# A change to a kernel

A Trainium2 kernel in raw Bass. Each change is traced through the code before it is run; then its result is given, and at the end why.

## The inputs

From the reference program:

~~~python
kernel_name = 'mk_prb_d2_jaxref_r8_c255a3'
~~~

The reference program's inputs, by name, type and shape:

~~~text
L0_attn_hidden_states: float32 [2, 1024, 256]
L0_attn_Wq: float32 [256, 256]
L0_attn_Wk: float32 [256, 256]
L0_attn_Wv: float32 [256, 256]
L0_attn_Wo: float32 [256, 256]
L0_attn_bank_weights: float32 [16, 4]
L0_attn_memories: float32 [4, 16, 16, 16]
L0_attn_memory_norms: float32 [4, 16, 16]
L0_ffn_w_gating: float32 [2, 256, 1024]
L0_ffn_w_linear: float32 [1024, 256]
L1_attn_wq: float32 [256, 3072]
L1_attn_wkv_a: float32 [256, 128]
L1_attn_wkv_b: float32 [64, 4096]
L1_attn_wo: float32 [2048, 256]
L1_attn_kv_norm_w: float32 [64]
L1_ffn_W_router: float32 [256, 8]
L1_ffn_W_gate: float32 [256, 688]
L1_ffn_W_up: float32 [256, 688]
L1_ffn_W_down: float32 [688, 256]
L1_ffn_sA_gate: float32 [256, 8]
L1_ffn_sB_gate: float32 [8, 688]
L1_ffn_sA_up: float32 [256, 8]
L1_ffn_sB_up: float32 [8, 688]
L1_ffn_sA_down: float32 [688, 8]
L1_ffn_sB_down: float32 [8, 256]
L1_ffn_A_gate: float32 [8, 256, 8]
L1_ffn_B_gate: float32 [8, 8, 688]
L1_ffn_A_up: float32 [8, 256, 8]
L1_ffn_B_up: float32 [8, 8, 688]
L1_ffn_A_down: float32 [8, 688, 8]
L1_ffn_B_down: float32 [8, 8, 256]
L1_ffn_expert_bias: float32 [8]
~~~

## The kernel

This version passes the check below. Parts that the changes do not touch are left out, as marked.

~~~python
import concourse.bass as bass
from concourse import mybir
from contextlib import ExitStack
B, T, D = 2, 1024, 256
H0, D0, NB = 16, 16, 4
HID = 1024
H, NOPE, ROPE, VD, KVR = 16, 128, 64, 128, 64
E, RANK, DFF = 8, 8, 688
CH = 512
NC = T // CH
TPC = CH // 128
# ... lines 12 to 17 stand in the diff
RING = 4
LAG = 3
ROWS_SLOT = (1, 5)
GELU_C, GELU_S = 0.044677734375, 0.796875
C_ID, C_MASK, C_SEL = 0, 128, 256
# ... lines 23 to 27 left out
def fused_two_layers(nc, x_in, const_in, wq0_in, wo0_in, mem_in, mnorm_in, mrow_in, bw_in, bwself_in,
# ... lines 29 to 33 left out
    with ctx:
        def sb(name, shape, dt=fp32):
            return ctx.enter_context(nc.sbuf_tensor(name, shape, dt))
        def sem(name):
            return ctx.enter_context(nc.semaphore(name))
        xg = sb("xg", [128, NC, TPC, D])
# ... lines 40 to 49 left out
        wq0 = sb("wq0", [128, KD, D])
        wo0 = sb("wo0", [128, KD, D])
# ... lines 52 to 59 left out
        wl8 = sb("wl8", [128, HID // 128, D], fp8)
        WQH = sb("WQH", [128, KD, H, 128], bf16)
        WQL = sb("WQL", [128, KD, H, 128], bf16)
        GH = sb("GH", [128, H // 2, D], bf16)
        GL = sb("GL", [128, H // 2, D], bf16)
        KVH = sb("KVH", [128, KD, 128], bf16)
# ... lines 66 to 81 stand in the diff
        LAT = sb("LAT", [128, T // 128, 130], bf16)
        XH = sb("XH", [128, KD, CH], bf16)
        XL = sb("XL", [128, KD, CH], bf16)
        nhalf = sb("nhalf", [128, TPC])
        linv = sb("linv", [128, TPC])
# ... lines 87 to 96 left out
        class Cut:
            def __init__(self):
                self.at = 0
            def take(self, words, dt=fp32):
                a = arena[:, self.at:self.at + words]
                self.at += words
                assert self.at <= ARENA, self.at
                return a if dt == fp32 else a.bitcast(dt)
        cut = Cut()
        r_gu = cut.take(KD * 2 * DFF).rearrange("p (k g d) -> p k g d", k=KD, g=2)
        r_wd = cut.take(NM * D).rearrange("p (m d) -> p m d", m=NM)
        r_lora = cut.take(DFF + D)
        r_bgu = cut.take(DFF)
        r_ad = cut.take(NM * 64).rearrange("p (m d) -> p m d", m=NM)
        r_bd = cut.take(D)
        r_kva = cut.take(KD * 128).rearrange("p (k d) -> p k d", k=KD)
        r_wkT = cut.take(H * 64).rearrange("p (h d) -> p h d", h=H)
        assert cut.at <= H * CH
        cut = Cut()
        QTH = cut.take(H * CH // 2, bf16).rearrange("p (h n) -> p h n", h=H)
        QTL = cut.take(H * CH // 2, bf16).rearrange("p (h n) -> p h n", h=H)
# ... lines 118 to 120 left out
        PH = cut.take(6 * CH // 2, bf16).rearrange("p (b n) -> p b n", b=6)
        PL = cut.take(6 * CH // 2, bf16).rearrange("p (b n) -> p b n", b=6)
        cv = cut.take(TPC * 66).rearrange("p (t c) -> p t c", t=TPC)
        ctok = cut.take(TPC * 128).rearrange("p (t c) -> p t c", t=TPC)
        cut = Cut()
        cut.at = H * CH
        ex = cut.take(KD * CH).rearrange("p (k n) -> p k n", k=KD)
        sig = cut.take(KD * CH).rearrange("p (k n) -> p k n", k=KD)
        sn = cut.take(4 * CH).rearrange("p (b n) -> p b n", b=4)
        rnorm = cut.take(CH // 2)
        rsplit = cut.take(CH // 2, bf16)
        r_wg = arena[:, cut.at:cut.at + 2 * KD * HID].rearrange("p (k g d) -> p k g d", k=KD, g=2)
        gcp = cut.take(4 * CH, bf16).rearrange("p (b g n) -> p b g n", b=4, g=2)
        ucp = cut.take(4 * CH, bf16).rearrange("p (b g n) -> p b g n", b=4, g=2)
        inner = cut.take(2 * CH, bf16).rearrange("p (b g n) -> p b g n", b=2, g=2)
        tanhg = cut.take(2 * CH, bf16).rearrange("p (b g n) -> p b g n", b=2, g=2)
        r_wl = arena[:, cut.at:cut.at + 8 * D].rearrange("p (k d) -> p k d", k=8)
        act8 = cut.take(8 * CH // 4, fp8).rearrange("p (k n) -> p k n", k=8)
        combT = cut.take(KD * CH).rearrange("p (k n) -> p k n", k=KD)
        fb = cut.take(TPC * D // 2, bf16).rearrange("p (t d) -> p t d", t=TPC)
        xq8 = cut.take(KD * CH // 4, fp8).rearrange("p (k n) -> p k n", k=KD)
        l0_low = cut.at
        xn = cut.take(TPC * D).rearrange("p (t d) -> p t d", t=TPC)
        xnT = cut.take(KD * CH).rearrange("p (k n) -> p k n", k=KD)
        r_wqT = cut.take(H * D).rearrange("p (h d) -> p h d", h=H)
        cut = Cut()
# ... lines 147 to 154 left out
        ZH = cut.take(CH // 2, bf16)
        ZL = cut.take(CH // 2, bf16)
# ... lines 157 to 161 left out
        kss = cut.take(TPC)
        knr = cut.take(TPC)
        tt = cut.take(2 * CH).rearrange("p (b n) -> p b n", b=2)
        a1 = cut.take(2 * CH).rearrange("p (b n) -> p b n", b=2)
        hf = cut.take(2 * CH).rearrange("p (b n) -> p b n", b=2)
# ... lines 167 to 174 stand in the diff
        assert cut.at <= l0_low
        ps = ctx.enter_context(nc.psum_tensor("ps", [128, 8, 512], fp32))
        def token_major(bank, t):
            return ps[:, bank + t // 2, (t % 2) * 256:(t % 2) * 256 + D]
        def token_major_all(bank):
            return ps[:, bank:bank + 2, :].rearrange("p b (t d) -> p (b t) d", t=2)
        loads = ["ident", "const", "small", "wq0", "l0", "wg", "wl", "lora", "gu", "wd", "tail", "kva", "wq", "late"]
        ld = {n: sem("loaded_" + n) for n in loads}
        x_loaded = [sem(f"x_loaded{c}") for c in range(NC)]
        sums_ready = sem("sums_ready")
        prep_mm = sem("prep_mm")
        prep_sum = sem("prep_sum")
        prep_hi = sem("prep_hi")
        prep_lo = sem("prep_lo")
        prep_small = sem("prep_small")
        prep_link = sem("prep_link")
        wq_hi = sem("wq_hi")
        wq_lo = sem("wq_lo")
        wqr_hi = sem("wqr_hi")
        g_hi = sem("g_hi")
        g_lo = sem("g_lo")
# ... lines 196 to 201 stand in the diff
        combT_ready y0_ready y1_ready y1_added fb_ready ra_ready th_ready kvc_ready kvs_ready kss_ready knr_ready ktok_ready
        kT_ready kth_ready ktl_ready xaw_ready xawT_ready zh_ready zl_ready m_ready tt_ready hf_ready hh_ready hs_ready
        z_ready zw_ready z2T_ready z2h_ready z2l_ready y2_ready
        qp_ready qn_ready qc_ready qr_ready qrope_parts qt_ready qth_ready qtl_ready
        rough_ready max_ready nm_ready maxd_ready st_ready ph_ready pl_ready pv_done
        cv_ready linv_ready ctok_ready ct_ready cth_ready ctl_ready
        o_ready out_added""".split()
        S = {n: sem(n) for n in names}
        stored = sem("stored")
# ... lines 211 to 215 left out
        def unit_columns(c, u):
            return slice(min(at for _, _, at in UNITS[c][u]), CH)
# ... lines 218 to 225 left out
            return (3 if final else 7) if c else (2 if final else 3)
        GU, WD, WQ, G = 0, 4, 4 + NM // 2, 8 + NM // 2
        def prep_bank(i):
            if i < WD:
                return ps[:, 0:2, :].rearrange("p b n -> p (b n)")
# ... lines 231 to 236 stand in the diff
            return i // TPC, i % TPC
        def first_unit(i, units):
            return [i - 7] if 0 <= i - 7 < units else []
        def row(c):
            return slice(c * CH, (c + 1) * CH)
        @block.sync
        def _(sp):
            def load(dst, src, name):
                sp.dma_start(dst, src).then_inc(ld[name], 16)
# ... lines 246 to 256 left out
            load(r_gu.rearrange("p k g n -> p k (g n)"), wgu_in.rearrange("(k p) g n -> p k (g n)", p=128), "gu")
            load(r_wd[:, 0:NM - 1, :], wd_in[0:(NM - 1) * 128, :].rearrange("(m p) n -> p m n", p=128), "wd")
            load(r_wd[0:FM[-1][1], NM - 1, :], wd_in[(NM - 1) * 128:DFF, :], "wd")
            load(r_kva, wkva_in.rearrange("(k p) n -> p k n", p=128), "tail")
            load(r_bgu, bgu_in, "tail")
            load(r_ad[:, 0:NM - 1, :], ad_in[0:(NM - 1) * 128, :].rearrange("(m p) n -> p m n", p=128), "tail")
            load(r_ad[0:FM[-1][1], NM - 1, :], ad_in[(NM - 1) * 128:DFF, :], "tail")
            load(r_bd[0:64, :], bd_in, "tail")
# ... lines 265 to 277 left out
                    sp.dma_start(out_rows(b, c), xg[:, c]).then_inc(stored, 16)
                    if b + 1 < B:
                        sp.wait_ge(stored, 16 * (b * NC + c + 1))
                        sp.dma_start(xg[:, c], x_rows(b + 1, c)).then_inc(x_loaded[c], 16)
            sp.wait_ge(stored, 16 * B * NC)
# ... lines 283 to 288 stand in the diff
                    ts = slice(2 * g, 2 * g + 2)
                    pool.wait_ge(S["var_ready"], (n * 2 + l) * 2 + g + 1)
                    nc.gpsimd.tensor_tensor(rstd[:, ts], ve[:, ts], nhalf[:, ts], ALU.pow) \
                        .then_inc(S["rstd_ready"], 1)
            def split_small():
                w = FM[-1][1]
# ... lines 295 to 301 stand in the diff
                pool.wait_ge(prep_link, len(pairs))
                for high, low, full in pairs:
                    nc.gpsimd.tensor_tensor(low, full, high, ALU.subtract).then_inc(prep_small, 1)
            def prep_low(i):
# ... lines 306 to 313 stand in the diff
                    last.then_inc(prep_lo, 1)
            row_scales(0, 0)
            split_small()
            for i in range(WQ):
                prep_low(i)
# ... lines 319 to 375 left out
        def _(act):
            def load(dst, src, name):
                act.dma_start(dst, src).then_inc(ld[name], 16)
# ... lines 379 to 385 left out
            nc.scalar.activation(bsm[:, 4:8], bw[:, :], ACT.Exp, bias=bsm[:, 0:1]).then_inc(prep_act, 1)
            nc.scalar.activation(bsm[:, 8:9], bwself[:, :], ACT.Exp, bias=bsm[:, 0:1]).then_inc(prep_act, 1)
            def prep_high(i):
                if i < WQ:
# ... lines 390 to 398 stand in the diff
                    k, hh = (i - WQ) // 2, (i - WQ) % 2
                    act.wait_ge(prep_mm, i + 1)
                    nc.scalar.activation(WQH[:, k, 8 * hh:8 * hh + 8, 0:64],
                                         prep_bank(i).rearrange("p (h d) -> p h d", h=8), ACT.Copy, scale=SCALE) \
                        .then_inc(wq_hi, 1)
                else:
                    j = i - G
                    act.wait_ge(prep_mm, i + 1)
                    nc.scalar.copy(GH[:, 2 * j:2 * j + 2, :], prep_bank(i).rearrange("p (h d) -> p h d", h=2)) \
                        .then_inc(g_hi, 1)
            def rope_high(k):
                act.wait_ge(ld["late"], 48)
                nc.scalar.activation(WQH[:, k, :, 64:128], r_wqr[:, k], ACT.Copy, scale=SCALE).then_inc(wqr_hi, 1)
            def layer0(n):
                act.wait_ge(S["xT_ready"], 2 * n + 1)
                nc.scalar.copy(xnT, ps[:, 6:8, :]).then_inc(S["xnT_ready"], 1)
# ... lines 415 to 417 left out
                def copies(q):
                    i = n * 4 + q
                    act.wait_ge(S["gu_ready"], i + 1)
                    nc.scalar.copy(gcp[:, q], ps[:, 2:4, :]).then_inc(S["gate_copied"], 1)
                    nc.scalar.copy(ucp[:, q], ps[:, 4:6, :]).then_inc(S["up_copied"], 1)
# ... lines 423 to 446 left out
                nc.scalar.copy(combT, ps[:, 6:8, :]).then_inc(S["combT_ready"], 1)
# ... lines 448 to 452 left out
                for g in range(2):
                    act.wait_ge(S["y0_ready"], 2 * n + g + 1)
                    nc.scalar.copy(fb[:, 2 * g:2 * g + 2], ps[:, 6 + g, :].rearrange("p (t d) -> p t d", t=2)) \
                        .then_inc(S["fb_ready"], 1)
                prep(WQ + 2, WQ + 3)
            def layer1(n):
                b, c = n // NC, n % NC
                act.wait_ge(S["xT_ready"], 2 * n + 2)
                nc.scalar.copy(xnT, ps[:, 6:8, :]).then_inc(S["xnT_ready"], 1)
                act.wait_ge(S["ra_ready"], n + 1)
                nc.scalar.activation(th, token_major_all(0)[:, :, 0:E], ACT.Tanh, scale=0.5) \
                    .then_inc(S["th_ready"], 1)
                act.wait_ge(S["kvc_ready"], n + 1)
                nc.scalar.copy(kvs, ps[:, 6, :].rearrange("p (t c) -> p t c", t=TPC)).then_inc(S["kvs_ready"], 1)
# ... lines 467 to 480 stand in the diff
                gate_tanh(1)
                act.wait_ge(S["kT_ready"], n + 1)
                nc.scalar.copy(KTH[:, row(c)], ps[:, 7, :]).then_inc(S["kth_ready"], 1)
                hidden_high(0)
                hidden_high(1)
                for m in range(2, NM):
                    gate_tanh(m)
                    hidden_high(m)
                    if n == 0:
                        if m < 4:
# ... lines 491 to 497 stand in the diff
                    if i >= 4:
                        act.wait_ge(S["qt_ready"], u - 3)
                    nc.scalar.copy(qtok[:, i % 4], ps[:, i % 2, :].rearrange("p (h c) -> p h c", h=4)) \
                        .then_inc(S["qn_ready"], 1)
                def q_high(i):
                    u, (q, t) = n * 16 + i, query_step(i)
                    act.wait_ge(S["qt_ready"], u + 1)
                    nc.scalar.copy(QTH[:, 4 * q:4 * q + 4, t * 128:t * 128 + 128],
# ... lines 506 to 525 left out
                def copy_context(h, par):
# ... lines 527 to 529 left out
                    nc.scalar.copy(cv[:, :, 0:65], context_bank(par)[:, :, 0:65]).then_inc(S["cv_ready"], 1)
                def context_high(pair):
                    act.wait_ge(S["ct_ready"], n * (H // 2) + pair + 1)
                    nc.scalar.copy(QTH[:, pair, :] if isinstance(pair, int) else
# ... lines 534 to 564 left out
        def _(dve):
            v = nc.vector
            count = [0]
            def own(ins):
                count[0] += 1
                ins.then_inc(prep_dve, 1)
                dve.wait_ge(prep_dve, count[0])
            k_link = [0]
            def linked(ins):
                k_link[0] += 1
                ins.then_inc(link, 1)
                dve.wait_ge(link, k_link[0])
            def row_stats(n, l, before=None):
                c = n % NC
                halves = [range(2 * g, 2 * g + 2) for g in range(2)]
                for g, ts in enumerate(halves):
                    if before:
                        before(g)
                    for t in ts:
                        ins = v.bn_stats(stats[:, t, :], xg[:, c, t, :])
                    if g:
                        linked(ins)
                for ts in halves:
                    for t in ts:
                        ins = v.bn_aggr(mv[:, t, :], stats[:, t, :])
                linked(ins)
                for g in range(2):
                    s = slice(2 * g, 2 * g + 2)
                    v.tensor_scalar(ve[:, s], mv[:, s, 1], LN_EPS, None, ALU.add).then_inc(S["var_ready"], 1)
            def normalise_rows(n, l):
                i, c = 2 * n + l, n % NC
                for g in range(2):
                    dve.wait_ge(S["rstd_ready"], 2 * i + g + 1)
                    for t in (2 * g, 2 * g + 1):
                        ins = v.tensor_scalar(xn[:, t, :], xg[:, c, t, :], mv[:, t, 0:1], rstd[:, t:t + 1],
                                              ALU.subtract, ALU.mult)
                    ins.then_inc(S["xn_ready"], 1)
            def prep_add(i):
                dve.wait_ge(prep_mm, i + 1)
                if i < WD:
                    if i == GU:
                        dve.wait_ge(ld["gu"], 16)
                    k, g = i // 2, i % 2
                    ins = v.scalar_tensor_tensor(r_gu[:, k, g, :], prep_bank(i)[:, 0:DFF], 1.0 / RANK, r_gu[:, k, g, :],
                                                 ALU.mult, ALU.add)
                else:
                    if i == WD:
                        dve.wait_ge(ld["wd"], 32)
                    for a, (m, w) in enumerate(wd_blocks(i - WD)):
                        ins = v.scalar_tensor_tensor(r_wd[0:w, m, :], prep_bank(i)[0:w, a * D:a * D + D],
                                                     1.0 / RANK, r_wd[0:w, m, :], ALU.mult, ALU.add)
                ins.then_inc(prep_sum, 1)
            def query_weights_low(j):
                dve.wait_ge(wq_hi, j + 1)
                k, hh = j // 2, j % 2
                v.scalar_tensor_tensor(WQL[:, k, 8 * hh:8 * hh + 8, 0:64],
                                       prep_bank(WQ + j).rearrange("p (h d) -> p h d", h=8), SCALE,
                                       WQH[:, k, 8 * hh:8 * hh + 8, 0:64], ALU.mult, ALU.subtract) \
                    .then_inc(wq_lo, 1)
            def rope_weights_low(k):
                dve.wait_ge(wqr_hi, k + 1)
                v.scalar_tensor_tensor(WQL[:, k, :, 64:128], r_wqr[:, k], SCALE, WQH[:, k, :, 64:128],
                                       ALU.mult, ALU.subtract)
            def output_weights_low(j):
                dve.wait_ge(g_hi, j + 1)
                v.tensor_tensor(GL[:, 2 * j:2 * j + 2, :], prep_bank(G + j).rearrange("p (h d) -> p h d", h=2),
                                GH[:, 2 * j:2 * j + 2, :], ALU.subtract).then_inc(g_lo, 1)
            v.memset(onesb[:, :], 1.0)
            v.memset(LAT[:, :, 64:65], 1.0)
            dve.wait_ge(ld["small"], 48)
# ... lines 635 to 638 left out
            def add_output(n, t):
                dve.wait_ge(S["o_ready"], n * TPC + t + 1)
                v.tensor_tensor(xg[:, n % NC, t], xg[:, n % NC, t], ps[:, output_bank(n, t), 0:D],
                                ALU.add) \
                    .then_inc(S["out_added"], 1)
            def layer0(n, prev):
# ... lines 645 to 652 left out
                if prev is None:
# ... lines 654 to 663 left out
                    dve.wait_ge(ld["const"], 16)
# ... lines 665 to 668 left out
                for g in range(KD):
                    dve.wait_ge(S["e_ready"], KD * n + g + 1)
                    linked(v.tensor_scalar(ex[:, g], ex[:, g], 1.0, None, ALU.min))
                    ins = v.scalar_tensor_tensor(sig[:, g], ps[:, 6 + g, :], 1.0, ex[:, g], ALU.add, ALU.max)
                ins.then_inc(S["sig_ready"], 1)
                if prev is None:
                    dve.wait_ge(ld["wg"], 16)
# ... lines 676 to 678 left out
                def gelu_inner(q):
                    dve.wait_ge(S["sq_ready"], n * 4 + q + 1)
                    t = inner[:, q % 2]
                    linked(v.tensor_tensor(t, t, gcp[:, q], ALU.mult))
                    linked(v.tensor_scalar(t, t, GELU_C, None, ALU.mult))
                    linked(v.tensor_tensor(t, t, gcp[:, q], ALU.add))
                    v.tensor_scalar(t, t, GELU_S, None, ALU.mult).then_inc(S["inner_ready"], 1)
                def gelu_outer(*qs):
                    def step_of(ins):
                        k_link[0] += 1
                        ins.then_inc(link, 1)
# ... lines 690 to 713 left out
                linked(v.tensor_scalar(rnorm, ps[:, 6, 0:CH // 2], MEM_EPS, None, ALU.max))
                linked(v.reciprocal(rnorm, rnorm))
                linked(v.tensor_scalar(rnorm, rnorm, bankw[:, :], None, ALU.mult))
                for r in range(2):
                    ins = v.tensor_copy(rsplit[0:64, r * CH // 2:(r + 1) * CH // 2], rnorm[64 * r:64 * r + 64, :])
                linked(ins)
                for r in range(2):
                    tok = slice(r * CH // 2, (r + 1) * CH // 2)
                    ins = v.tensor_tensor(rsplit[64:128, tok], rnorm[64 * r:64 * r + 64, :], rsplit[0:64, tok],
                                          ALU.subtract)
                ins.then_inc(S["r_ready"], 1)
                if prev is None:
                    dve.wait_ge(ld["wl"], 16)
# ... lines 727 to 751 left out
                def add_feed_forward(g):
                    dve.wait_ge(S["fb_ready"], 2 * n + g + 1)
                    ts = slice(2 * g, 2 * g + 2)
                    linked(v.tensor_tensor(xg[:, c, ts], xg[:, c, ts], fb[:, ts], ALU.add))
                row_stats(n, 1, add_feed_forward)
                normalise_rows(n, 1)
                output(3)
                if prev is None:
# ... lines 760 to 767 stand in the diff
                    .then_inc(S["xsplit_ready"], 1)
                dve.wait_ge(S["th_ready"], n + 1)
                linked(v.tensor_scalar(th, th, 1.0, 0.5, ALU.add, ALU.mult))
                linked(v.tensor_tensor(bi, th, ebias[:, :].unsqueeze(1).broadcast_to([128, TPC, E]), ALU.add))
                mine = bi.unsqueeze(3).broadcast_to([128, TPC, E, E])
                other = bi.unsqueeze(2).broadcast_to([128, TPC, E, E])
                v.tensor_tensor(cmp1, other, mine, ALU.is_gt)
                linked(v.tensor_tensor(cmp2, other, mine, ALU.is_equal))
                linked(v.tensor_tensor(cmp2, cmp2, tri.unsqueeze(1).broadcast_to([128, TPC, E, E]), ALU.mult))
                linked(v.tensor_tensor(cmp1, cmp1, cmp2, ALU.add))
                linked(v.tensor_reduce(rank, cmp1, AX.X, ALU.add))
                linked(v.scalar_tensor_tensor(wex, rank, 2.0, th, ALU.is_lt, ALU.mult))
                linked(v.tensor_reduce(den, wex, AX.X, ALU.add))
                linked(v.tensor_scalar(den, den, 1e-8, None, ALU.add))
                linked(v.reciprocal(den, den))
                linked(v.scalar_tensor_tensor(wex, wex, 1.0 / RANK,
                                              den.unsqueeze(2).broadcast_to([128, TPC, E]), ALU.mult, ALU.mult))
                by_rank = wex.unsqueeze(3).broadcast_to([128, TPC, E, RANK])
                for g in range(2):
                    a = token_major_all(0)[:, :, E + 64 * g:E + 64 * g + 64]
                    ins = v.tensor_tensor(xaw[:, :, 64 * g:64 * g + 64].rearrange("p t (e r) -> p t e r", e=E),
                                          a.rearrange("p t (e r) -> p t e r", e=E), by_rank, ALU.mult)
                ins.then_inc(S["xaw_ready"], 1)
                dve.wait_ge(S["kvs_ready"], n + 1)
                linked(v.tensor_tensor(ksq, kvs[:, :, 0:64], kvs[:, :, 0:64], ALU.mult))
                linked(v.tensor_reduce(kss, ksq, AX.X, ALU.add))
# ... lines 794 to 797 left out
                linked(v.tensor_tensor(kr2[:, :, 32:64], kvs[:, :, 64:96], sn_t[:, :, 32:64], ALU.mult))
                v.tensor_tensor(ktok[:, :, 64:128], kr1, kr2, ALU.add)
                dve.wait_ge(S["zh_ready"], n + 1)
                v.tensor_tensor(ZL, ps[:, 1, :], ZH, ALU.subtract).then_inc(S["zl_ready"], 1)
                dve.wait_ge(S["knr_ready"], n + 1)
                linked(v.tensor_tensor(ktok[:, :, 0:64], kvs[:, :, 0:64],
                                       knr.unsqueeze(2).broadcast_to([128, TPC, 64]), ALU.mult))
                v.tensor_tensor(ktok[:, :, 0:64], ktok[:, :, 0:64],
                                kvw[:, :].unsqueeze(1).broadcast_to([128, TPC, 64]), ALU.mult) \
# ... lines 807 to 822 stand in the diff
                lat = LAT[:, TPC * c:TPC * c + TPC, :]
                linked(v.tensor_copy(lat[:, :, 0:64], ktok[:, :, 0:64]))
                linked(v.tensor_tensor(lat[:, :, 65:129], ktok[:, :, 0:64], lat[:, :, 0:64], ALU.subtract))
                dve.wait_ge(S["kth_ready"], n + 1)
                v.tensor_tensor(KTL[:, row(c)], ps[:, 7, :], KTH[:, row(c)], ALU.subtract) \
# ... lines 828 to 830 left out
                for m in range(2, NM):
# ... lines 832 to 834 left out
                        if m < 4:
                            rope_weights_low(m - 2)
                        output_weights_low(m - 2)
                dve.wait_ge(S["z_ready"], n + 1)
                v.tensor_tensor(zw.rearrange("p t (e r) -> p t e r", e=E),
# ... lines 840 to 846 stand in the diff
                def rope_sin(i):
                    u, (q, t) = n * 16 + i, query_step(i)
                    src, p = qtok[:, i % 4], i % 2
                    sa = sin[:, TPC * c + t, 0:32].unsqueeze(1).broadcast_to([128, 4, 32])
                    sb_ = sin[:, TPC * c + t, 32:64].unsqueeze(1).broadcast_to([128, 4, 32])
# ... lines 852 to 863 left out
                def q_low(i):
                    u, (q, t) = n * 16 + i, query_step(i)
                    dve.wait_ge(S["qth_ready"], u + 1)
                    v.tensor_tensor(QTL[:, 4 * q:4 * q + 4, t * 128:t * 128 + 128],
                                    ps[:, 2 + i % 2, :].rearrange("p (h c) -> p h c", h=4),
                                    QTH[:, 4 * q:4 * q + 4, t * 128:t * 128 + 128], ALU.subtract) \
# ... lines 870 to 886 left out
                def p_low(h, par, u):
                    p, cols = weight_buffer(c, par, u), unit_columns(c, u)
                    dve.wait_ge(S["ph_ready"], unit_number(b, c, h, u) + 1)
                    v.tensor_tensor(PL[:, p, cols], ps[:, score_bank(c, u), cols], PH[:, p, cols], ALU.subtract) \
# ... lines 891 to 894 left out
                def context_low(pair):
                    dve.wait_ge(S["cth_ready"], n * (H // 2) + pair + 1)
                    at = (lambda q: q[:, pair, :]) if isinstance(pair, int) else \
                        (lambda q: q[:, bass.ds(pair, 1), :].rearrange("p a n -> p (a n)"))
                    v.tensor_tensor(at(QTL), ps[:, turned_bank(c, pair), :], at(QTH), ALU.subtract).then_inc(S["ctl_ready"], 1)
# ... lines 900 to 956 left out
        def _(pe):
            mm = nc.tensor.matmul
            def prep_product(i):
                if i < WD:
                    k, g = i // 2, i % 2
                    if i == GU:
                        pe.wait_ge(ld["lora"], 16)
# ... lines 964 to 967 left out
                    for n0, n1 in ((0, 512), (512, DFF)):
                        last = mm(prep_bank(i)[:, n0:n1], sa, r_lora[32 * g:32 * g + RANK, D + n0:D + n1],
                                  start=True, stop=True)
                elif i < WQ:
                    pe.wait_ge(prep_sum, WD if i < WD + 2 else i - 1)
                    for a in range(2):
                        m0, w = FM[2 * (i - WD) + a]
                        last = mm(prep_bank(i)[0:w, a * D:a * D + D], r_lora[64:64 + RANK, m0:m0 + w],
                                  r_lora[64:64 + RANK, DFF:DFF + D], start=True, stop=True)
                elif i < G:
                    k, hh = (i - WQ) // 2, (i - WQ) % 2
                    if i < WQ + 2:
                        pe.wait_ge(prep_sum, i - 1)
                        pe.wait_ge(ld["wq"], 32)
                    else:
                        pe.wait_ge(wq_lo, i - WQ - 1)
                    for a in range(8):
                        h = 8 * hh + a
                        last = mm(prep_bank(i)[:, 64 * a:64 * a + 64], r_wqT[:, h, 128 * k:128 * k + 128], r_wkT[:, h, :],
                                  start=True, stop=True)
                else:
                    j = i - G
                    if j == 0:
                        pe.wait_ge(ld["late"], 48)
                    else:
                        pe.wait_ge(g_lo, j)
                    for a in range(2):
                        for r in range(2):
                            h = 2 * (2 * j + a) + r
                            last = mm(prep_bank(i)[64 * r:64 * r + 64, a * D:a * D + D], r_wvT[:, h, :], r_wo[:, h, :],
                                      start=True, stop=True)
                last.then_inc(prep_mm, 1)
            def split3(ps_out, pairs, start=True, stop=True):
                for i, ((lh, ll), (rh, rl_)) in enumerate(pairs):
                    mm(ps_out, lh, rh, start=start and i == 0, stop=False)
                    mm(ps_out, lh, rl_, start=False, stop=False)
                    last = mm(ps_out, ll, rh, start=False, stop=stop and i == len(pairs) - 1)
                return last
# ... lines 1006 to 1013 left out
            def output_half(n, i):
                t, half = i // 2, i % 2
                tok = slice(t * 128, t * 128 + 128)
# ... lines 1017 to 1022 left out
                last = split3(ps[:, output_bank(n, t), 0:D], [((QTH[:, h, tok], QTL[:, h, tok]), (GH[:, h, :], GL[:, h, :]))
# ... lines 1024 to 1027 left out
            def layer0(n, prev):
# ... lines 1029 to 1036 left out
                def normaliser():
                    pe.wait_ge(S["sig_ready"], n + 1)
                    for r in range(2):
                        for k in range(KD):
                            last = mm(ps[64 * r:64 * r + 64, 6, 0:CH // 2], mnorm[:, k, :],
                                      sig[:, k, r * CH // 2:(r + 1) * CH // 2], start=k == 0, stop=k == KD - 1)
                    last.then_inc(S["norm_ready"], 1)
                if prev is None:
                    pe.wait_ge(ld["ident"], 16)
                    transposes(2 * n)
                    pe.wait_ge(ld["const"], 16)
                    pe.wait_ge(prep_dve, 2)
                    mm(ps[0:64, 0, 0:1], blk[0:64, :], bsm[:, 1:2], start=True, stop=True).then_inc(sums_ready, 1)
                    pe.wait_ge(ld["wq0"], 16)
                pe.wait_ge(S["xnT_ready"], 2 * n + 1)
                for g in range(KD):
                    for k in range(KD):
                        last = mm(ps[:, 6 + g, :], wq0[:, k, g * 128:g * 128 + 128], xnT[:, k, :],
                                  start=k == 0, stop=k == KD - 1)
                    last.then_inc(S["q_ready"], 1)
                def ffn0(q):
# ... lines 1058 to 1062 left out
                    for g in range(2):
                        for a in range(2):
                            h = 2 * q + a
                            for k in range(KD):
                                last = mm(ps[:, 2 + 2 * g + a, :], wg8[:, k, g, h * 128:h * 128 + 128],
                                          xq8[:, k, :], start=k == 0, stop=k == KD - 1)
                    last.then_inc(S["gu_ready"], 1)
                if prev is None:
                    pe.wait_ge(ld["l0"], 48)
# ... lines 1072 to 1082 left out
                def spread(j):
                    if j >= 4:
                        pe.wait_ge(S["sn_ready"], n * 8 + j - 3)
                    mm(ps[:, 2 + j % 4, :], selb[:, j, :], rsplit[:, :], start=True, stop=True) \
                        .then_inc(S["rbc_ready"], 1)
                def combine(j):
                    g, bank = j // 4, j % 4
                    pe.wait_ge(S["sn_ready"], n * 8 + j + 1)
                    mm(ps[:, 6 + g, :], mem[:, j, :], sn[:, j % 4], start=bank == 0, stop=bank == 3) \
# ... lines 1092 to 1108 left out
                for t in range(TPC):
                    for k in range(KD):
                        last = mm(token_major(6, t), combT[:, k, t * 128:t * 128 + 128], wo0[:, k, :],
# ... lines 1112 to 1116 left out
                for q in range(4):
                    pe.wait_ge(S["act8_ready"], n * 4 + q + 1)
                    for g in range(2):
                        for k in (2 * q, 2 * q + 1):
                            for t in (2 * g, 2 * g + 1):
                                last = mm(token_major(6, t), act8[:, k, t * 128:t * 128 + 128], wl8[:, k, :],
# ... lines 1123 to 1128 left out
            def layer1(n):
                b, c = n // NC, n % NC
                transposes(2 * n + 1)
                pe.wait_ge(S["xnT_ready"], 2 * n + 2)
                if n:
                    pe.wait_ge(S["out_added"], n * TPC)
                else:
# ... lines 1136 to 1142 stand in the diff
                                  start=k == 0, stop=k == KD - 1)
                last.then_inc(S["ra_ready"], 1)
                pe.wait_ge(S["xsplit_ready"], n + 1)
                for t in range(TPC):
                    tok = slice(t * 128, t * 128 + 128)
                    last = split3(ps[:, 6, tok], [((XH[:, k, tok], XL[:, k, tok]), (KVH[:, k, :], KVL[:, k, :]))
                                                  for k in range(KD)])
                last.then_inc(S["kvc_ready"], 1)
                def gate_up(m):
# ... lines 1152 to 1163 stand in the diff
                                      [((BGH[r, m0:m0 + w], BGL[r, m0:m0 + w]), (ZH[r, :], ZL[r, :]))], start=False)
                    last.then_inc(S["m_ready"], 1)
                gate_up(0)
                pe.wait_ge(S["xaw_ready"], n + 1)
                for t in range(TPC):
# ... lines 1169 to 1176 left out
                    last = nc.tensor.transpose(ps[:, 7, t * 128:t * 128 + 128], ktok[:, t, :], ident)
                last.then_inc(S["kT_ready"], 1)
                for m in range(2, NM):
                    gate_up(m)
                    gate_up_experts(m)
# ... lines 1182 to 1203 stand in the diff
                if n == 0:
                    pe.wait_ge(g_lo, 4)
                for t in range(TPC):
                    last = nc.tensor.transpose(ps[0:64, 0, t * 128:t * 128 + 128], zw[:, t, :], ident)
                last.then_inc(S["z2T_ready"], 1)
                down(range(4, NM))
# ... lines 1210 to 1218 stand in the diff
                    tok = slice(t * 128, t * 128 + 128)
                    if i >= 2:
                        pe.wait_ge(S["qn_ready"], u - 1)
                    split3(ps[:, i % 2, :],
                           [((XH[:, k, tok], XL[:, k, tok]),
# ... lines 1224 to 1244 left out
                def rough_scores(h, j):
# ... lines 1246 to 1253 left out
                    last = mm(ps[:, bank, 0:w], query(QTH, h, t, t + 1), KTH[:, half * 512:half * 512 + w],
                              start=True, stop=half < c)
                    if half == c:
                        last = mm(ps[:, bank, w - 128:w], identb[:, :], maskb[:, :], start=False, stop=True)
                    last.then_inc(S["rough_ready"], 1)
                NU = len(UNITS[c])
                def scores(h, u):
# ... lines 1261 to 1265 left out
                    for k, (j, t0, at) in enumerate(UNITS[c][u]):
                        dst, key = ps[:, score_bank(c, u), at:at + (TPC - t0) * 128], slice(j * 128, j * 128 + 128)
                        qh, ql = query(QTH, h, t0, TPC), query(QTL, h, t0, TPC)
                        mm(dst, KTH[:, key], qh, start=k == 0, stop=False)
                        mm(dst, KTH[:, key], ql, start=False, stop=False)
                        mm(dst, KTL[:, key], qh, start=False, stop=False)
                        if j >= TPC * c:
                            mm(dst[:, 0:128], maskb[:, :], identb[:, :], start=False, stop=False)
                def less_max(h, par, u):
                    if u == 0:
                        pe.wait_ge(S["maxd_ready"], n * H + h + 1)
                    for k, (j, t0, at) in enumerate(UNITS[c][u]):
                        last = mm(ps[:, score_bank(c, u), at:at + (TPC - t0) * 128], onesb[:, :],
# ... lines 1279 to 1281 left out
                def values(h, par, u, turned=None):
# ... lines 1283 to 1288 left out
                    for k, (j, t0, at) in enumerate(UNITS[c][u]):
                        for t in range(t0, TPC):
                            dst, tok = context_bank(par)[:, t, :], slice(at + (t - t0) * 128, at + (t - t0) * 128 + 128)
                            mm(dst[:, 0:65], PH[:, p, tok], LAT[:, j, 0:65], start=u == 0 and t == 0, stop=False)
                            mm(dst[:, 0:64], PH[:, p, tok], LAT[:, j, 65:129], start=False, stop=False)
                            last = mm(dst[:, 0:65], PL[:, p, tok], LAT[:, j, 0:65], start=False,
# ... lines 1295 to 1378 left out
def kernel(**inputs):
# ... lines 1380 to 1386 left out
    for g in range(KD):
        for n in range(NB):
            for h in range(8):
                r = slice(h * D0, (h + 1) * D0)
# ... lines 1391 to 1393 left out
    wq = i["L1_attn_wq"].reshape(D, H, NOPE + ROPE)
    wkv = i["L1_attn_wkv_b"].reshape(KVR, H, NOPE + VD)
    a_gate = i["L1_ffn_A_gate"].transpose(1, 0, 2).reshape(D, E * RANK)
    a_up = i["L1_ffn_A_up"].transpose(1, 0, 2).reshape(D, E * RANK)
    lora = np.zeros((72, DFF + D), np.float32)
    for g, (a, bm) in enumerate((("sA_gate", "sB_gate"), ("sA_up", "sB_up"), ("sA_down", "sB_down"))):
# ... lines 1400 to 1402 left out
    arrays = {
# ... lines 1404 to 1425 left out
        "bgu": np.concatenate([i["L1_ffn_B_gate"].reshape(64, DFF), i["L1_ffn_B_up"].reshape(64, DFF)], 0),
        "ad": i["L1_ffn_A_down"].transpose(1, 0, 2).reshape(DFF, 64),
        "bd": i["L1_ffn_B_down"].reshape(64, D),
# ... lines 1429 to 1431 left out
    ins, args = {}, []
    for name, a in arrays.items():
        a = np.ascontiguousarray(a)
        ins[name + "_dram"] = a
        args.append(nc.dram_tensor(name + "_dram", a.shape, mybir.dt.from_np(a.dtype), kind="ExternalInput").ap())
    args.append(nc.dram_tensor("out_dram", (B, T, D), mybir.dt.float32, kind="ExternalOutput").ap())
    fused_two_layers(nc, *args)
    r = run_bass_kernel_spmd(nc, [ins], core_ids=[0])
    return r.results[0]["out_dram"]
~~~

## The check

Each version is built for the chip and then run in the instruction-level simulator with its race detector on. The run must end, and the outputs must be finite and agree with the reference within bounds. A version can fail by a data race, a semaphore race, a deadlock, NaN or inf, wrong values, a read of memory that it has not written, or a refusal by the build. The simulator fills memory that was never written with NaN and refuses most reads of bytes that still belong to an earlier tile.

## Change 1, to the kernel above

~~~diff
--- before.py
+++ after.py
@@ -12,6 +12,9 @@
 KD = D // 128
 FM = [(m * 128, min(128, DFF - m * 128)) for m in range((DFF + 127) // 128)]
 NM = len(FM)
+FULL, REST = FM[-1]
+UP = FULL + 64
+GUP = UP + DFF
 SCALE = (NOPE + ROPE) ** -0.5
 LN_EPS, MEM_EPS, RMS_EPS = 1e-5, 1e-6, 1e-6
 MASKED = -1e30
@@ -66,16 +69,18 @@
         KVL = sb("KVL", [128, KD, 128], bf16)
         kvw = sb("kvw", [128, KVR])
         ra = sb("ra", [128, KD, 136])
-        GUH = sb("GUH", [128, KD, 2, DFF], bf16)
-        GUL = sb("GUL", [128, KD, 2, DFF], bf16)
+        GUH = sb("GUH", [128, KD, GUP], bf16)
+        GUL = sb("GUL", [128, KD, GUP], bf16)
         WDH = sb("WDH", [128, NM, D], bf16)
         WDL = sb("WDL", [128, NM, D], bf16)
         BGH = sb("BGH", [128, DFF], bf16)
         BGL = sb("BGL", [128, DFF], bf16)
         ADH = sb("ADH", [128, NM, 64], bf16)
         ADL = sb("ADL", [128, NM, 64], bf16)
-        BDH = sb("BDH", [64, D], bf16)
-        BDL = sb("BDL", [64, D], bf16)
+        BRH = sb("BRH", [128, 128], bf16)
+        BRL = sb("BRL", [128, 128], bf16)
+        BDH = sb("BDH", [128, D], bf16)
+        BDL = sb("BDL", [128, D], bf16)
         ebias = sb("ebias", [128, E])
         KTH = sb("KTH", [128, T], bf16)
         KTL = sb("KTL", [128, T], bf16)
@@ -167,8 +172,7 @@
         HH = cut.take(NM * CH // 2, bf16).rearrange("p (m n) -> p m n", m=NM)
         HL = cut.take(NM * CH // 2, bf16).rearrange("p (m n) -> p m n", m=NM)
         zw = cut.take(TPC * 64).rearrange("p (t c) -> p t c", t=TPC)
-        Z2H = cut.take(CH // 2, bf16)
-        Z2L = cut.take(CH // 2, bf16)
+        Z2 = cut.take(CH // 2, bf16)
         r_wvT = cut.take(H * 64).rearrange("p (h d) -> p h d", h=H)
         r_wo = cut.take(H * D).rearrange("p (h d) -> p h d", h=H)
         r_wqr = cut.take(KD * H * 64).rearrange("p (k h d) -> p k h d", k=KD, h=H)
@@ -196,6 +200,7 @@
         prep_dve = sem("prep_dve")
         prep_act = sem("prep_act")
         half_set = sem("half_set")
+        pads_set = sem("pads_set")
         link = sem("dve_link")
         names = """var_ready rstd_ready xn_ready xT_ready xnT_ready xq8_ready xsplit_ready q_ready e_ready sig_ready
         gu_ready gate_copied up_copied sq_ready inner_ready tanh_ready act8_ready norm_ready r_ready rbc_ready sn_ready comb_done
@@ -231,6 +236,11 @@
             return ps[:, 0 if i >= G else (i - WD) % 2, :]
         def wd_blocks(j):
             return [(2 * j + a, FM[2 * j + a][1]) for a in range(2)]
+        def rows_of(m):
+            return 128 if m < NM - 1 else 64
+        def projection_columns(g):
+            return [(slice(0, DFF), slice(0, DFF))] if g == 0 else \
+                [(slice(UP + REST, GUP), slice(0, FULL)), (slice(UP, UP + REST), slice(FULL, DFF))]
         def output_bank(n, t):
             return (0, 1, 4, 5)[t] if n == B * NC - 1 else t % 2
         def query_step(i):
@@ -283,6 +293,9 @@
         @block.gpsimd
         def _(pool):
             nc.gpsimd.memset(nhalf[:, :], -0.5).then_inc(half_set, 1)
+            for part in (GUH[:, :, DFF:UP], GUL[:, :, DFF:UP], BRH[:, :], BRL[:, :], BDL[:, :],
+                         WDH[:, NM - 1, :], WDL[:, NM - 1, :], ADH[:, NM - 1, :], ADL[:, NM - 1, :]):
+                nc.gpsimd.memset(part, 0.0).then_inc(pads_set, 1)
             pool.wait_ge(half_set, 1)
             def row_scales(n, l):
                 for g in range(2):
@@ -295,7 +308,7 @@
                 pairs = [(KVH[:, :, :], KVL[:, :, :], r_kva), (BGH[:, :], BGL[:, :], r_bgu),
                          (ADH[:, 0:NM - 1, :], ADL[:, 0:NM - 1, :], r_ad[:, 0:NM - 1, :]),
                          (ADH[0:w, NM - 1, :], ADL[0:w, NM - 1, :], r_ad[0:w, NM - 1, :]),
-                         (BDH[:, :], BDL[:, :], r_bd[0:64, :])]
+                         (BDH[0:64, :], BDL[0:64, :], r_bd[0:64, :])]
                 pool.wait_ge(ld["tail"], 80)
                 for high, _, full in pairs:
                     nc.gpsimd.tensor_copy(high, full).then_inc(prep_link, 1)
@@ -306,8 +319,10 @@
                 pool.wait_ge(prep_hi, i + 1)
                 if i < WD:
                     k, g = i // 2, i % 2
-                    nc.gpsimd.tensor_tensor(GUL[:, k, g, :], r_gu[:, k, g, :], GUH[:, k, g, :], ALU.subtract) \
-                        .then_inc(prep_lo, 1)
+                    for dst, src_cols in projection_columns(g):
+                        last = nc.gpsimd.tensor_tensor(GUL[:, k, dst], r_gu[:, k, g, src_cols], GUH[:, k, dst],
+                                                       ALU.subtract)
+                    last.then_inc(prep_lo, 1)
                 else:
                     for m, w in wd_blocks(i - WD):
                         last = nc.gpsimd.tensor_tensor(WDL[0:w, m, :], r_wd[0:w, m, :], WDH[0:w, m, :], ALU.subtract)
@@ -390,9 +405,14 @@
                     act.wait_ge(prep_sum, i + 1)
                 if i < WD:
                     k, g = i // 2, i % 2
-                    nc.scalar.copy(GUH[:, k, g, :], r_gu[:, k, g, :]).then_inc(prep_hi, 1)
+                    for dst, src_cols in projection_columns(g):
+                        ins = nc.scalar.copy(GUH[:, k, dst], r_gu[:, k, g, src_cols])
+                    ins.then_inc(prep_hi, 1)
                 elif i < WQ:
                     for m, w in wd_blocks(i - WD):
+                        if m == NM - 1:
+                            act.wait_ge(pads_set, 9)
+                            nc.scalar.copy(WDH[64:64 + w, m, :], r_wd[0:w, m, :])
                         last = nc.scalar.copy(WDH[0:w, m, :], r_wd[0:w, m, :])
                     last.then_inc(prep_hi, 1)
                 elif i < G:
@@ -467,14 +487,14 @@
                 act.wait_ge(S["xawT_ready"], n + 1)
                 nc.scalar.copy(ZH, ps[:, 1, :]).then_inc(S["zh_ready"], 1)
                 def gate_tanh(m):
-                    i, w = n * NM + m, FM[m][1]
+                    i, w = n * NM + m, rows_of(m)
                     act.wait_ge(S["m_ready"], i + 1)
                     if m >= 2:
                         act.wait_ge(S["hf_ready"], i - 1)
                     nc.scalar.activation(tt[0:w, m % 2], ps[0:w, 2 + 2 * (m % 2), :], ACT.Tanh, scale=0.5) \
                         .then_inc(S["tt_ready"], 1)
                 def hidden_high(m):
-                    w = FM[m][1]
+                    w = rows_of(m)
                     act.wait_ge(S["hf_ready"], n * NM + m + 1)
                     nc.scalar.copy(HH[0:w, m], hf[0:w, m % 2]).then_inc(S["hh_ready"], 1)
                 gate_tanh(0)
@@ -491,7 +511,7 @@
                             rope_high(m - 2)
                         prep_high(G + m - 2)
                 act.wait_ge(S["z2T_ready"], n + 1)
-                nc.scalar.copy(Z2H[0:64, :], ps[0:64, 0, :]).then_inc(S["z2h_ready"], 1)
+                nc.scalar.copy(Z2[0:64, :], ps[0:64, 0, :]).then_inc(S["z2h_ready"], 1)
                 def copy_queries(i):
                     u = n * 16 + i
                     act.wait_ge(S["qp_ready"], u + 1)
@@ -760,8 +780,19 @@
                     query_weights_low(2)
                     query_weights_low(3)
                     dve.wait_ge(ld["kva"], 48)
+            def last_block_weights():
+                dve.wait_ge(pads_set, 9)
+                dve.wait_ge(ld["tail"], 80)
+                for g in range(2):
+                    r, at = slice(64 * g, 64 * g + 64), slice(64 * g, 64 * g + REST)
+                    linked(v.tensor_copy(BRH[r, at], r_bgu[r, FULL:DFF]))
+                    v.tensor_tensor(BRL[r, at], r_bgu[r, FULL:DFF], BRH[r, at], ALU.subtract).then_inc(prep_small, 1)
+                v.tensor_copy(ADH[64:64 + REST, NM - 1, :], r_ad[0:REST, NM - 1, :]).then_inc(prep_small, 1)
+                v.tensor_copy(BDH[64:128, :], r_bd[0:64, :]).then_inc(prep_small, 1)
             def layer1(n):
                 b, c = n // NC, n % NC
+                if n == 0:
+                    last_block_weights()
                 dve.wait_ge(S["xnT_ready"], 2 * n + 2)
                 linked(v.tensor_copy(XH[:, :, :], xnT))
                 v.tensor_tensor(XL[:, :, :], xnT, XH[:, :, :], ALU.subtract) \
@@ -807,16 +838,18 @@
                     .then_inc(S["ktok_ready"], 1)
                 dve.wait_ge(S["ktok_ready"], n + 1)
                 def hidden(m):
-                    i, p, w = n * NM + m, m % 2, FM[m][1]
+                    i, p, w = n * NM + m, m % 2, rows_of(m)
+                    up = ps[:, 3 + 2 * p, :] if m < NM - 1 else ps[64:128, 2 + 2 * p, :]
                     dve.wait_ge(S["tt_ready"], i + 1)
                     linked(v.scalar_tensor_tensor(a1[0:w, p], tt[0:w, p], 1.0, ps[0:w, 2 + 2 * p, :],
                                                   ALU.add, ALU.mult))
-                    v.scalar_tensor_tensor(hf[0:w, p], a1[0:w, p], 0.5, ps[0:w, 3 + 2 * p, :],
+                    v.scalar_tensor_tensor(hf[0:w, p], a1[0:w, p], 0.5, up,
                                            ALU.mult, ALU.mult).then_inc(S["hf_ready"], 1)
                 def hidden_low(m):
-                    w = FM[m][1]
+                    w = rows_of(m)
+                    low = HL[:, m] if m < NM - 1 else HH[64:128, m]
                     dve.wait_ge(S["hh_ready"], n * NM + m + 1)
-                    v.tensor_tensor(HL[0:w, m], hf[0:w, m % 2], HH[0:w, m], ALU.subtract) \
+                    v.tensor_tensor(low, hf[0:w, m % 2], HH[0:w, m], ALU.subtract) \
                         .then_inc(S["hs_ready"], 1)
                 hidden(0)
                 hidden(1)
@@ -840,7 +873,7 @@
                                 ps[:, 1, 0:TPC * 64].rearrange("p (t e r) -> p t e r", t=TPC, e=E),
                                 by_rank, ALU.mult).then_inc(S["zw_ready"], 1)
                 dve.wait_ge(S["z2h_ready"], n + 1)
-                v.tensor_tensor(Z2L[0:64, :], ps[0:64, 0, :], Z2H[0:64, :], ALU.subtract) \
+                v.tensor_tensor(Z2[64:128, :], ps[0:64, 0, :], Z2[0:64, :], ALU.subtract) \
                     .then_inc(S["z2l_ready"], 1)
                 dve.wait_ge(S["y2_ready"], n + 1)
                 linked(v.tensor_tensor(xg[:, c], xg[:, c], token_major_all(6), ALU.add))
@@ -1136,7 +1169,7 @@
                     pe.wait_ge(ld["kva"], 48)
                     pe.wait_ge(wq_lo, 4)
                     pe.wait_ge(prep_lo, WQ)
-                    pe.wait_ge(prep_small, 5)
+                    pe.wait_ge(prep_small, 9)
                 for t in range(TPC):
                     for k in range(KD):
                         last = mm(token_major(0, t)[:, 0:136], xnT[:, k, t * 128:t * 128 + 128], ra[:, k, :],
@@ -1152,12 +1185,22 @@
                     m0, w = FM[m]
                     if m >= 2:
                         pe.wait_ge(S["hf_ready"], n * NM + m - 1)
+                    if m == NM - 1:
+                        split3(ps[:, 2 + 2 * (m % 2), :],
+                               [((GUH[:, k, m0:m0 + 128], GUL[:, k, m0:m0 + 128]), (XH[:, k, :], XL[:, k, :]))
+                                for k in range(KD)], stop=False)
+                        return
                     for g in range(2):
-                        split3(ps[0:w, 2 + 2 * (m % 2) + g, :],
-                               [((GUH[:, k, g, m0:m0 + w], GUL[:, k, g, m0:m0 + w]), (XH[:, k, :], XL[:, k, :]))
+                        at = m0 + g * (UP + REST)
+                        split3(ps[:, 2 + 2 * (m % 2) + g, :],
+                               [((GUH[:, k, at:at + 128], GUL[:, k, at:at + 128]), (XH[:, k, :], XL[:, k, :]))
                                 for k in range(KD)], stop=False)
                 def gate_up_experts(m):
                     m0, w = FM[m]
+                    if m == NM - 1:
+                        split3(ps[:, 2 + 2 * (m % 2), :], [((BRH[:, :], BRL[:, :]), (ZH, ZL))], start=False) \
+                            .then_inc(S["m_ready"], 1)
+                        return
                     for g in range(2):
                         r = slice(64 * g, 64 * g + 64)
                         last = split3(ps[0:w, 2 + 2 * (m % 2) + g, :],
@@ -1182,22 +1225,27 @@
                     if n == 0:
                         prep_product(G + m - 2)
                 pe.wait_ge(S["ktl_ready"], n + 1)
+                def both_halves(dst, high_over_low, high_twice, low_over_zero, stop):
+                    mm(dst, high_over_low, high_twice, start=False, stop=False)
+                    return mm(dst, high_over_low, low_over_zero, start=False, stop=stop)
                 def down(ms):
                     for m in ms:
-                        w = FM[m][1]
                         pe.wait_ge(S["hs_ready"], n * NM + m + 1)
                         for t in range(TPC):
                             tok = slice(t * 128, t * 128 + 128)
-                            split3(token_major(6, t), [((HH[0:w, m, tok], HL[0:w, m, tok]),
-                                                        (WDH[0:w, m, :], WDL[0:w, m, :]))],
-                                   start=m == 0 and t % 2 == 0, stop=False)
+                            if m < NM - 1:
+                                split3(token_major(6, t), [((HH[:, m, tok], HL[:, m, tok]), (WDH[:, m, :], WDL[:, m, :]))],
+                                       start=m == 0 and t % 2 == 0, stop=False)
+                            else:
+                                both_halves(token_major(6, t), HH[:, m, tok], WDH[:, m, :], WDL[:, m, :], stop=False)
                 down((0, 1, 2))
                 pe.wait_ge(S["hs_ready"], n * NM + NM)
                 for t in range(TPC):
                     tok = slice(t * 128, t * 128 + 128)
-                    last = split3(ps[:, 1, t * 64:t * 64 + 64],
-                                  [((HH[0:w, m, tok], HL[0:w, m, tok]), (ADH[0:w, m, :], ADL[0:w, m, :]))
-                                   for m, (_, w) in enumerate(FM)])
+                    split3(ps[:, 1, t * 64:t * 64 + 64], [((HH[:, m, tok], HL[:, m, tok]), (ADH[:, m, :], ADL[:, m, :]))
+                                                          for m in range(NM - 1)], stop=False)
+                    last = both_halves(ps[:, 1, t * 64:t * 64 + 64], HH[:, NM - 1, tok],
+                                       ADH[:, NM - 1, :], ADL[:, NM - 1, :], stop=True)
                 last.then_inc(S["z_ready"], 1)
                 down((3,))
                 pe.wait_ge(S["zw_ready"], n + 1)
@@ -1210,9 +1258,7 @@
                 pe.wait_ge(S["z2l_ready"], n + 1)
                 for t in range(TPC):
                     tok = slice(t * 128, t * 128 + 128)
-                    last = split3(token_major(6, t),
-                                  [((Z2H[0:64, tok], Z2L[0:64, tok]), (BDH[:, :], BDL[:, :]))], start=False,
-                                  stop=t % 2 == 1)
+                    last = both_halves(token_major(6, t), Z2[:, tok], BDH[:, :], BDL[:, :], stop=t % 2 == 1)
                 last.then_inc(S["y2_ready"], 1)
                 def project(i):
                     u, (q, t) = n * 16 + i, query_step(i)
~~~

### Trace

1. Hunks in order.
 - Constants FULL, REST, UP, GUP.
 - GUH/GUL flattened to [128, KD, GUP]; BRH/BRL added; BDH/BDL grow to 128 rows.
 - Z2H/Z2L become one Z2, so r_wvT, r_wo and r_wqr move down 256 words.
 - New semaphore `pads_set`; helpers `rows_of` and `projection_columns`.
 - Pool: nine memsets; BDH/BDL pairs limited to rows 0:64; GUL written in pieces.
 - Act: GUH written in pieces, second copy of the last WDH block, 64-row tanh and HH copies, Z2[0:64].
 - DVE: `last_block_weights`, the `up` slice in `hidden`, the low half into HH[64:128, 5], Z2[64:128].
 - PE: `prep_small` 9, single-bank gate/up for m=5, `both_halves` in down, z and y2.

2. Column arithmetic. DFF=688, so FM has five 128-wide blocks and (640, 48): NM=6, FULL=640, REST=48, UP=704, GUP=1392. For g=0, `slice(0, DFF)` fills 0:688. For g=1, source 0:640 goes to 752:1392 and source 640:688 to 704:752. The pad 688:704 is memset. These cover 0:1392 with no overlap, so the pad memset shares no bytes with Act's GUH or Pool's GUL writes.

3. Reads in `gate_up`. `at = m0 + g * (UP + REST)`: m=0, g=1 reads 752:880, source 0:128. m=4, g=1 reads 1264:1392, source 512:640, ending exactly at GUP. m=5 reads 640:768: 48 gate columns, 16 zeros, 48 up columns, then 752:768, which is up source 0:16 and not zero. Do output rows 112:128 of bank 4 corrupt anything? They pair with gate rows 48:64. Those are zero from the projection, and zero from BRH columns 48:64. `a1` is (tanh(0)+1)*0 = 0 and hf is 0 times a finite number, hence 0. Rows 48:64 of HH and their low halves are zero, so the extra rows do no harm.

4. Expert term for m=5. BRH rows 0:64 hold columns 0:48 and rows 64:128 hold columns 64:112. ZH has gate ranks in rows 0:64 and up ranks in 64:128, as the old `ZH[r, :]` used it. The block-diagonal product gives gate in output rows 0:48 and up in 64:112. `start=False` joins the open group on the same 128 rows of bank 4, and `m_ready` still rises once per m.

5. Bank reuse. `gate_up(5)` waits hf_ready ≥ 6n+4, which is hidden(3), the last user of banks 4 and 5. `gate_tanh(5)` reads ps[0:64, 4] after m_ready 6n+6; `hidden(5)` reads ps[0:64, 4] and ps[64:128, 4] after tt_ready 6n+6. Act is finished with the bank when DVE starts, so there is no collision. A middle trip, m=2, waits hf_ready 6n+1 for banks 2 and 3 as before.

6. Operand legality in `hidden(5)`. Inputs are a1[0:64] in SBUF and ps[64:128] in PSUM. The Trainium skill's vector-engine page applies its start-quadrant hang and the compiler refusal to two SBUF inputs; here only one is SBUF, and only one tensor is in PSUM. `hidden_low(5)` has hf and HH both starting at partition 0, with output at 64. The Z2 low write has PSUM 0 and SBUF 0 inputs. Every BRL input starts at 64g. Starts are 0 or 64 and no operand passes partition 128.

7. Algebra of `both_halves`. HH[:, 5] is high over low. With WDH holding the high weights in 0:48 and 64:112, the first product gives hh*wh + hl*wh. WDL has rows 0:48 low and zeros below, giving hh*wl. That equals the three products of `split3`. ADH gets rows 64:112 from DVE. BDH gets 64:128 from DVE, while BDL[64:128] is memset. Z2 follows the same form. In z, `split3` over m=0..4 keeps start at its first product and `stop=False`, then `both_halves` stops. Each t group ends before the next start clears bits.

8. Are any new bytes unwritten? HH[0:64, 5] comes from Act and HH[64:128, 5] from DVE. WDH/WDL/ADH/ADL block 5 is memset on all 128 rows. BDH rows are 0:64 Pool and 64:128 DVE. BRH/BRL are memset in full. Nothing stays NaN.

9. Memset against later writers. The list has 9 parts and `pads_set` reaches 9. Act waits 9 before both WDH block-5 copies. Pool's WDL[0:48] write follows `prep_hi` of that step, so it is ordered through Act. DVE waits 9 before BRH, BRL and ADH[64:112]. That leaves Pool's own ADH[0:48] copy after Pool's ADH memset, and the BDL, ADL pair, with no wait on pads_set. Could a core run them backwards? The Trainium skill's GPSIMD page says each core serves its own 16 partitions and takes N+1 after finishing its share of N; the hazard it names is reading partitions another core wrote. Here both instructions start at partition 0, so the same core writes each byte in program order. A write over a write is therefore ordered per core.

10. `prep_small` totals. Pool adds 5. DVE adds 2 in the loop, plus ADH, plus BDH: 4. PE waits 9, the full total, so no subset of increments can meet it. The linked BRH write precedes each BRL read. `prep_lo` ≥ WQ carries the pads, GUH and WDH to PE.

11. Deadlock check. DVE enters `last_block_weights` needing pads_set and `tail` 80 (five loads: kva, bgu, two ad, bd). Neither depends on PE's layer1. PE's transposes(1) stand before its wait. Act's wait on the pads depends on Pool's first instructions only, which wait for nothing. No cycle appears.

12. Raw data lifetime. r_bgu, r_ad and r_bd lie at words 5232 to 6560, where layer-1 buffers or QTL may alias. DVE's new reads come before its own layer-1 writes. Act's first printed layer-1 write after xnT waits ra_ready, which follows PE's prep_small 9. xnT is above l0_low. So the reads finish before any printed reuse.

13. The arena shift. The late raw tensors start 256 words lower, in the space Z2L had, so they overlap none of the layer-1 buffers taken before them in the same cut. Which layer-0 buffers lie there, and what the late load waits for, is in left-out lines. Printed layer-0 order puts older data lower (ex, sig, sn) and later-lived act8, combT and fb higher, so the move heads away from the latest users. The closing assert has more slack.

14. Space. GUH and GUL grow 64 bytes each and BRH/BRL add 512: 640 bytes per partition. BDH/BDL already reserved all partitions. The total cannot be formed from the printed lines, and the growth is small.

15. Weighing. No step led to a failure. The riskiest new access is PE's full 128-row read of HH[:, 5, tok], closed by `pe.wait_ge(S["hs_ready"], n * NM + NM)` over both writers. The remaining doubts are the unseen late-load gate and strictness over Pool's own write-after-write. The forecast is a pass.

Verdict before the run: it passes the check (chance of passing: 82 in 100).

### Result

The version failed with a data race.

~~~text
RaceCondition: Single-core race (core 0)
WRITE(ADH) without proper synchronization with prior op WRITE(ADH) which is Pool instruction #13, but this WRITE is only synchronized with Pool instructions through #5.
Prior Instruction I-100 :  PL Memset out=[dt.bfloat16@ADH_set+320:[[384, 128], [1, 64]]] mode=Const constant=0  update:S[pads_set]++1
Current Instruction I-111 :  PL TensorCopy out=[dt.bfloat16@ADH_set+320:[[384, 48], [1, 64]]] in=[dt.float32@arena_set+6240:[[27904, 48], [1, 64]]]  update:S[prep_link]++1
~~~

## Why change 1 failed

Another version passed the same check. Against the failing version:

~~~diff
--- before.py
+++ after.py
@@ -309,6 +309,7 @@
                          (ADH[:, 0:NM - 1, :], ADL[:, 0:NM - 1, :], r_ad[:, 0:NM - 1, :]),
                          (ADH[0:w, NM - 1, :], ADL[0:w, NM - 1, :], r_ad[0:w, NM - 1, :]),
                          (BDH[0:64, :], BDL[0:64, :], r_bd[0:64, :])]
+                pool.wait_ge(pads_set, 9)
                 pool.wait_ge(ld["tail"], 80)
                 for high, _, full in pairs:
                     nc.gpsimd.tensor_copy(high, full).then_inc(prep_link, 1)
~~~

The message names two Pool writes of the last ADH block. `nc.gpsimd.memset(part, 0.0).then_inc(pads_set, 1)` zeroes `ADH[:, NM - 1, :]` on 128 partitions (I-100). In `split_small`, `nc.gpsimd.tensor_copy(high, full)` then writes `ADH[0:w, NM - 1, :]`, 48 partitions of the same bytes (I-111). Between them Pool waits on `half_set`, the `row_scales` semaphores and `ld["tail"]`. None covers I-100, and the message says Pool is synchronised only through #5. Act and DVE wait for `pads_set`; Pool does not.

The repair's `pool.wait_ge(pads_set, 9)` needs all nine memset increments, so it orders I-100 before I-111. It covers the ADL and BDL memsets too, though Pool's later subtractions into those rows already come after its wait on `prep_link`. It is a real completion wait, not a silencing.

On a chip, both operands start at partition 0, so each byte is written by the same Q7 core, which by the GPSIMD page starts the next instruction only after finishing its share of the previous one. That page's measured hazard is a read across cores. Harm is therefore unlikely, but no page states landing order for two writes of one core, and no chip run is shown.

The trace in hindsight. Step 9 went wrong. It found the exact pair, "Pool's own ADH[0:48] copy after Pool's ADH memset", with ADL and BDL beside it and "no wait on pads_set". It then closed the question with "A write over a write is therefore ordered per core". That was an argument about Q7 cores, while the check is a race detector that wants a wait. The printed code hinted at this: the passing kernel's Pool waits `half_set` for its own memset of `nhalf`, and `prep_link` for its own copies, before using the results. The same step also took the page's hazard, a read of another core's partitions, as if it proved every other same-engine case ordered. Step 15 repeated the doubt as "strictness over Pool's own write-after-write" but still forecast a pass. Three of its figures recount correctly: GUP 1392, `prep_small` 9, 640 added bytes.

To carry over. When a change adds a memset of padding on Pool and the same queue later writes part of those bytes, look for a Pool wait that covers the memset, or an explicit drain, between the two. The message shows that the race detector does not accept Pool program order, even where both operands start at the same partition.
